# A change to a kernel

A Trainium2 kernel in Tile. Each change is traced through the code before it is run; then its result is given, and at the end why.

## The reference

~~~python
import numpy as np
import jax
import jax.numpy as jnp
def _softmax(x, axis=-1):
    return jax.nn.softmax(x, axis=axis)
def _gelu(x):
    return jax.nn.gelu(x, approximate=True)
def _silu(x):
    return jax.nn.silu(x)
def _sigmoid(x):
    return jax.nn.sigmoid(x)
def _layernorm(x, axis=-1, eps=1e-05):
    m = jnp.mean(x, axis=axis, keepdims=True)
    v = jnp.var(x, axis=axis, keepdims=True)
    return (x - m) / jnp.sqrt(v + eps)
def _scatter_add(tgt, idx, src, axis=0):
    return tgt.at[idx].add(src)
def _segment_sum(src, seg, n):
    return jax.ops.segment_sum(src, seg, n)
kernel_name = 'mk_gnn_resnorm_d1_gnn_r16_4ca5b6'
def setup_inputs(seed: int=0):
    np.random.seed(seed)
    _w = jnp.asarray
    def _rec_inputs():
        import jax
        import jax.numpy as jnp
        _gk = jax.random.key(seed)
        x = -0.0002221 + 1 * jax.random.normal(jax.random.fold_in(_gk, 1), (3125, 768), jnp.float32)
        _s = jax.random.randint(jax.random.fold_in(_gk, 2), (25000,), 0, 3125, jnp.int32)
        _d = jax.random.randint(jax.random.fold_in(_gk, 3), (25000,), 0, 3125, jnp.int32)
        _loop = jnp.arange(3125, dtype=jnp.int32)
        src = jnp.concatenate([_s, _d, _loop])
        dst = jnp.concatenate([_d, _s, _loop])
        _o = jnp.argsort(dst, stable=True)
        src = src[_o]
        dst = dst[_o]
        edge_type_3 = jax.random.randint(jax.random.fold_in(_gk, 12), (53125,), 0, 3, jnp.int32)
        return (x, src, dst, edge_type_3)
    x, src, dst, edge_type_3 = _rec_inputs()
    def _L0_gnn_setup():
        import jax, jax.numpy as jnp
        import numpy as np
        NEG_SLOPE = 0.2
        EPS = 1e-16
        N_NODES = 2048
        N_EDGES = 10000
        DIM = 768
        HEADS1 = 4
        OUT1 = DIM // HEADS1
        HEADS2 = 1
        OUT2 = DIM
        N_REL = 3
        def rgat_conv(x, W, q, k, b, src, dst, etype, heads, out_ch, n_nodes):
            xr = jnp.einsum('nd,rdf->rnf', x, W)
            oi = xr[etype, dst]
            oj = xr[etype, src]
            qi = oi @ q
            kj = oj @ k
            alpha = jax.nn.leaky_relu(qi + kj, NEG_SLOPE)
            m = jax.ops.segment_max(alpha, dst, num_segments=n_nodes)
            e = jnp.exp(alpha - m[dst])
            z = jax.ops.segment_sum(e, dst, num_segments=n_nodes)
            a = e / (z[dst] + EPS)
            msg = (a[:, :, None] * oj.reshape(-1, heads, out_ch)).reshape(-1, heads * out_ch)
            out = jax.ops.segment_sum(msg, dst, num_segments=n_nodes)
            return out + b
        key = jax.random.key(seed)
        ks = jax.random.split(key, 12)
        s = 0.02
        return {'x': jax.random.normal(ks[0], (N_NODES, DIM), dtype=jnp.float32), 'edge_index': jax.random.randint(ks[1], (2, N_EDGES), 0, N_NODES, dtype=jnp.int64), 'edge_type': jax.random.randint(ks[2], (N_EDGES,), 0, N_REL, dtype=jnp.int64), 'W1': jax.random.normal(ks[3], (N_REL, DIM, HEADS1 * OUT1), dtype=jnp.float32) * s, 'q1': jax.random.normal(ks[4], (HEADS1 * OUT1, HEADS1), dtype=jnp.float32) * s, 'k1': jax.random.normal(ks[5], (HEADS1 * OUT1, HEADS1), dtype=jnp.float32) * s, 'b1': jnp.zeros((HEADS1 * OUT1,), dtype=jnp.float32), 'W2': jax.random.normal(ks[6], (N_REL, DIM, HEADS2 * OUT2), dtype=jnp.float32) * s, 'q2': jax.random.normal(ks[7], (HEADS2 * OUT2, HEADS2), dtype=jnp.float32) * s, 'k2': jax.random.normal(ks[8], (HEADS2 * OUT2, HEADS2), dtype=jnp.float32) * s, 'b2': jnp.zeros((HEADS2 * OUT2,), dtype=jnp.float32)}
    _L0_gnn_all = _L0_gnn_setup()
    _L0_gnn_in = {k: v for k, v in _L0_gnn_all.items() if k in ('W1', 'q1', 'k1', 'b1', 'W2', 'q2', 'k2', 'b2')}
    del _L0_gnn_all
    return {'x': x, 'src': src, 'dst': dst, 'edge_type_3': edge_type_3, 'L0_gnn_W1': _L0_gnn_in['W1'], 'L0_gnn_q1': _L0_gnn_in['q1'], 'L0_gnn_k1': _L0_gnn_in['k1'], 'L0_gnn_b1': _L0_gnn_in['b1'], 'L0_gnn_W2': _L0_gnn_in['W2'], 'L0_gnn_q2': _L0_gnn_in['q2'], 'L0_gnn_k2': _L0_gnn_in['k2'], 'L0_gnn_b2': _L0_gnn_in['b2']}
def reference(x, src, dst, edge_type_3, L0_gnn_W1, L0_gnn_q1, L0_gnn_k1, L0_gnn_b1, L0_gnn_W2, L0_gnn_q2, L0_gnn_k2, L0_gnn_b2):
    import jax
    import jax.numpy as jnp
    def _L0_gnn_ref(x, edge_index, edge_type, W1, q1, k1, b1, W2, q2, k2, b2):
        import jax, jax.numpy as jnp
        import numpy as np
        NEG_SLOPE = 0.2
        EPS = 1e-16
        N_NODES = 2048
        N_EDGES = 10000
        DIM = 768
        HEADS1 = 4
        OUT1 = DIM // HEADS1
        HEADS2 = 1
        OUT2 = DIM
        N_REL = 3
        def rgat_conv(x, W, q, k, b, src, dst, etype, heads, out_ch, n_nodes):
            xr = jnp.einsum('nd,rdf->rnf', x, W)
            oi = xr[etype, dst]
            oj = xr[etype, src]
            qi = oi @ q
            kj = oj @ k
            alpha = jax.nn.leaky_relu(qi + kj, NEG_SLOPE)
            m = jax.ops.segment_max(alpha, dst, num_segments=n_nodes)
            e = jnp.exp(alpha - m[dst])
            z = jax.ops.segment_sum(e, dst, num_segments=n_nodes)
            a = e / (z[dst] + EPS)
            msg = (a[:, :, None] * oj.reshape(-1, heads, out_ch)).reshape(-1, heads * out_ch)
            out = jax.ops.segment_sum(msg, dst, num_segments=n_nodes)
            return out + b
        src, dst = (edge_index[0], edge_index[1])
        n = x.shape[0]
        h = rgat_conv(x, W1, q1, k1, b1, src, dst, edge_type, HEADS1, OUT1, n)
        h = jax.nn.elu(h)
        out = rgat_conv(h, W2, q2, k2, b2, src, dst, edge_type, HEADS2, OUT2, n)
        return out
    edge_index = jnp.stack([src, dst])
    x = _layernorm(x + _L0_gnn_ref(x, edge_index, edge_type_3, L0_gnn_W1, L0_gnn_q1, L0_gnn_k1, L0_gnn_b1, L0_gnn_W2, L0_gnn_q2, L0_gnn_k2, L0_gnn_b2), axis=-1)
    return x
_drawn_inputs = setup_inputs
def setup_inputs(seed=0):
    import zlib
    import numpy as np
    out = dict(_drawn_inputs(seed))
    spreads = {'L0_gnn_b1': (0.0, 0.1), 'L0_gnn_b2': (0.0, 0.1)}
    factors = {'L0_gnn_W1': 2.93, 'L0_gnn_q1': 8.0, 'L0_gnn_k1': 8.0, 'L0_gnn_q2': 8.0, 'L0_gnn_k2': 8.0}
    for name, (base, spread) in spreads.items():
        noise = np.random.default_rng([zlib.crc32(name.encode()), seed]).standard_normal(out[name].shape)
        drawn = base * np.exp(spread * noise) if base else spread * noise
        out[name] = jnp.asarray(drawn.astype(out[name].dtype))
    for name, factor in factors.items():
        out[name] = (out[name] * factor).astype(out[name].dtype)
    return out
~~~

## The kernel

This version passes the check below. Parts that the changes do not touch are left out, as marked.

~~~python
from contextlib import ExitStack
import concourse.bass as bass
import concourse.tile as tile
from concourse import mybir
from concourse._compat import with_exitstack
from concourse.masks import make_identity
F32 = mybir.dt.float32
F32R = mybir.dt.float32r
F16 = mybir.dt.float16
BF = mybir.dt.bfloat16
I32 = mybir.dt.int32
AF = mybir.ActivationFunctionType
ALU = mybir.AluOpType
AX = mybir.AxisListType
ENG = mybir.EngineType
PSUM = bass.MemoryType.PSUM
DRAM = bass.MemoryType.DRAM
P = 128
# ... lines 19 to 21 left out
BIG = float(2**100)
NOWHERE = 1 << 13
# ... lines 24 to 35 stand in the diff
    ctx: ExitStack,
    tc: tile.TileContext,
    x: bass.AP,
    src: bass.AP,
# ... lines 40 to 43 left out
):
    nc = tc.nc
    N, D = x.shape
    R = layers[0]["W"].shape[0]
    E = src.shape[0]
    NB = (N + P - 1) // P
    NP = NB * P
    DT = D // P
    HALF = D // 2
    l1, l2 = layers
    H1 = l1["H"]
    F1 = D // H1
    EP = 125
    ET = E // EP
    assert EP * ET == E and D % P == 0 and H1 == 4 and l2["H"] == 1 and R == 3
    RW = D + 4
# ... lines 60 to 77 stand in the diff
    row = keep.tile([P, P], F32, name="frow")
    G.iota(row, pattern=[[1, P]], base=0, channel_multiplier=0, allow_small_or_imprecise_dtypes=True)
    col = keep.tile([P, 1], F32, name="fcol")
    G.iota(col, pattern=[[0, 1]], base=0, channel_multiplier=1, allow_small_or_imprecise_dtypes=True)
# ... lines 82 to 95 stand in the diff
        c = work.tile(shape, F32, name="c3", bufs=2)
        V.tensor_copy(to[0], q)
        V.tensor_sub(c, q, to[0])
        V.tensor_copy(to[1], c)
        c2 = work.tile(shape, F32, name="c3", bufs=2)
        V.tensor_sub(c2, c, to[1])
        V.tensor_copy(to[2], c2)
    class Buffers:
# ... lines 104 to 117 left out
        def go(self):
            while self.waiting and self.spare:
                key = self.waiting.pop(0)
# ... lines 121 to 129 left out
    def prepare(work, bank, wide, half):
        def tile_(dt):
            return work.tile([EP, ET], dt, name="e", bufs=6)
# ... lines 133 to 140 stand in the diff
        V.memset(pad[:, 0:3], 8192.0 * BIG)
        V.memset(pad[:, 3], -BIG)
        V.memset(front, -BIG)
        V.memset(padb, 0.0)
        ones = work.tile([EP, 1], F32, name="ones")
        V.memset(ones, 1.0)
        yield
        def store(to, t):
            G.dma_start(to[FRONT:FRONT + E].rearrange("(p t) -> p t", p=EP), t)
        dB = tile_(F32)
        V.tensor_scalar(dB, di, BIG, None, op0=ALU.mult)
        store(ed_d[1], dB)
# ... lines 153 to 187 stand in the diff
        store(ed_d[3], df)
# ... lines 189 to 208 stand in the diff
        for i in range(DT // 2):
            pt = psum.tile([P, 2, 2 * P], F32, name=f"pt{i}", bufs=2)
# ... lines 211 to 215 left out
    def split_parts(work, pts, w, name="t"):
# ... lines 217 to 281 left out
    def nodes_kq(buf, pre, work, psum, bank, wk, kqs, wH, wL, qq, more, edges_ready):
# ... lines 283 to 318 left out
        def first(i):
# ... lines 320 to 354 left out
        for m in range(1, NCH + 2):
            if m >= NCH:
                place(m - 2, prod.pop(m - 2))
            elif m > 1:
                got[m] = turn(m)
# ... lines 360 to 371 stand in the diff
        if b in first_rows:
            i = rfirst[:, first_rows[b]]
# ... lines 374 to 382 stand in the diff
    a_st = {}
    xs = {}
# ... lines 385 to 397 stand in the diff
        if n < P:
            V.memset(xs[b], 0.0)
        nc.sync.dma_start(xs[b][:n], x[b * P:b * P + n, :])
    def second_weights(r, wH, wL):
        i = slice(r * DT, (r + 1) * DT)
        w = w2_d[r * DT * P:(r + 1) * DT * P, :].rearrange("(i p) (s c f) -> p s i c f", p=P, s=2, c=2)
        for c in range(2):
            for s, o in ((0, wH), (1, wL)):
                nc.scalar.dma_start(o.bitcast(F32)[:, i, c * HW:c * HW + HALF], w[:, s, :, c])
                yield
        V.tensor_copy(wH[:, i, HALF:HW], wkq2[:, i])
        V.tensor_sub(wL[:, i, HALF:HW], wkq2[:, i], wH[:, i, HALF:HW].bitcast(F32))
# ... lines 410 to 416 stand in the diff
            V.memset(t.rearrange("p (h f) -> p h f", h=H1)[:, :, F1:CW], 1.0)
        st = a_st
        def a_window(b):
            s = st[b]
            s["f"] = work.tile([H1 * SL, 3 * P + 1], F32, name="w", bufs=2)
            nc.sync.dma_start(s["f"], at(ed_d, 3, -P - 1, [[P, SL], [0, H1], [1, 3 * P + 1]], start(b, regs)))
# ... lines 423 to 443 stand in the diff
                            op=ALU.is_equal)
        def a_q2(b):
# ... lines 446 to 466 stand in the diff
            s = st[b]
            a = work.tile([P, SL, H1], F32, name="a", bufs=2)
            V.tensor_add(a, s["qe"], kts[b % 3])
            s["al"] = als[b % 2]
            V.scalar_tensor_tensor(s["al"][:, 1:SL + 1, :], a, NEG_SLOPE, a, op0=ALU.mult, op1=ALU.max)
        def a_max(b):
            s = st[b]
            pa = psum.tile([P, 512], F32, name="pa", bufs=1)
# ... lines 475 to 478 left out
        def a_scan(b):
            s = st[b]
            pa, f = s["pa"], s["f"]
            F, B = (share[i][:H1 * SL, b % 2 * HW:b % 2 * HW + n] for i, n in ((7, 3 * P), (8, 2 * P)))
# ... lines 483 to 485 left out
            s["e"] = work.tile([H1 * SL, P], F32, name="e", bufs=2)
            V.tensor_sub(s["e"], pa[:H1 * SL, P:2 * P], B[:, :P])
# ... lines 488 to 498 stand in the diff
        spare = {NB - 2: dict(name="kq2", bufs=1), NB - 1: dict(name="w2hl", bufs=1)}
        def d_turn(b):
            xr = xs.pop(b)
# ... lines 502 to 527 left out
        def d_row(b, r, c):
            po = st.pop(("po", b, r, c))
            if c == 0:
                n_rows.append(b)
            o = rows[len(n_rows) % 3]
            to = o.rearrange("p (h f) -> p h f", h=H1)[:, 2 * c:2 * c + 2, :F1]
            S.copy(to, po[:, :HALF].rearrange("p (h f) -> p h f", h=2))
            if c == 1:
                nc.sync.dma_start(
                    tab1[b * P * R:(b + 1) * P * R, :].rearrange("(p r) f -> p r f", r=R)[:, r, :], o)
        w2 = {}
        kq2 = work.tile([P, 2, D], F32, name="kq2", bufs=1)
        def w_load(i):
            if i == 0:
                for s, name in ((0, "k"), (1, "q")):
                    nc.sync.dma_start(kq2[:, s, :], l2[name].rearrange("f h -> h f").to_broadcast([P, D]))
            r, t = divmod(i, DT)
            w2[i] = share[3][:, :D]
            nc.sync.dma_start(w2[i], l2["W"][r, t * P:(t + 1) * P, :])
        def w_split(i):
# ... lines 548 to 551 left out
            for s in range(2):
                j = work.tile([P, D], BF, name="w2j", bufs=1)
# ... lines 554 to 572 stand in the diff
        def a_loads(b):
            a_load(pre, b)
        def a_loads2(b):
            a_load2(work, b)
        def x_next(b):
            x_load(pre, b)
        GB = NB - 4
# ... lines 580 to 594 stand in the diff
        for n in range(max(ev) + 1):
            for f, b in ev.get(n, ()):
                f(b)
            b, i = divmod(n, 6)
# ... lines 599 to 622 left out
    def phase2(work, psum, wH, wL):
# ... lines 624 to 626 left out
        gs = share
        NG = len(gs)
        rows = [work.tile([P, RW], F32, name=f"r2_{i}", bufs=1) for i in range(3)]
        for t in rows:
            V.memset(t[:, D + 2:D + 3], 1.0)
# ... lines 632 to 643 stand in the diff
        def whole(k):
            return k < 8 and k % 2 == 1
        def high(k):
            b, j = slot(k)
# ... lines 648 to 662 left out
        def low(k):
# ... lines 664 to 738 left out
        def d_row(b, r, c):
# ... lines 740 to 742 left out
            o = s["o"] = rows[(b * R + r) % 3] if c == 0 else s["o"]
            S.copy(o[:, c * HW:c * HW + wd], po[:, :wd])
            if c == 0:
                if r == 0:
# ... lines 747 to 772 stand in the diff
            when(e + 2 + SL, d_q, b)
        for k in range(max(ev) + 1):
            if k < NK:
# ... lines 776 to 787 left out
            for f, a in ev.get(k, []):
                f(*a)
            if k == NK + LAG:
# ... lines 791 to 814 stand in the diff
            s["f"] = work.tile([SL, 3 * P + 1], F32, name="f", bufs=2)
            nc.sync.dma_start(s["f"], at(ed_d, 3, -P - 1, [[P, SL], [1, 3 * P + 1]], r0))
            s["d"] = work.tile([1, CAP], BF, name="d", bufs=2)
            nc.sync.dma_start(s["d"], at(dr_d, 0, 0, [[CAP, 1], [1, CAP]], r0))
        def a_spread(b, i):
            s = blk[b]
            if i == 0:
                s["sT"] = work.tile([P, CAP], BF, name="sT", bufs=1)
# ... lines 823 to 826 left out
        def a_spread2(b, i):
            s = blk[b]
            bc, n = s["bc", i]
# ... lines 830 to 836 stand in the diff
                            op=ALU.is_equal)
        def a_q2(b):
            s = blk[b]
            nq = R * 3
            pq = s["pq"] = psum.tile([P, 512], F32, name="pq", bufs=1)
# ... lines 842 to 844 left out
        def a_q3(b):
            s = blk[b]
            oh = s["oh"]
            V.tensor_mul(oh, oh, s["pq"][:, :SL * R * 3].rearrange("p (j k) -> p j k", j=SL))
            s["qe"] = work.tile([P, SL], F32, name="qe", bufs=2)
            V.tensor_reduce(s["qe"], oh, AX.X, ALU.add)
# ... lines 851 to 859 stand in the diff
            pa = blk[b]["pa"] = psum.tile([P, 512], F32, name="pa", bufs=1)
            for c in range(3):
                T.transpose(pa[:SL, c * P:(c + 1) * P], als[b % 2][:, c:c + SL], ident)
        def a_scan(b):
            s = blk[b]
            pa, f = s["pa"], s["f"]
            F = work.tile([SL, 3 * P], F32, name="F", bufs=1)
# ... lines 867 to 875 left out
        def a_back(b):
            s = blk[b]
            T.transpose(s["pa"][:, 3 * P:3 * P + SL], s["e"], ident[:SL, :SL])
        def a_put(b):
# ... lines 880 to 883 left out
            V.tensor_scalar(s["np"], s["pa"][:, 3 * P:3 * P + SL], -1.0, None, op0=ALU.mult)
        def whole(k):
            return k % 3 == 0 if late(k) else k * WHOLE[0] % WHOLE[1] < WHOLE[0]
# ... lines 887 to 894 stand in the diff
                S.activation(sel, row, AF.Abs, bias=dl[:, b, j:j + 1], scale=-1.0)
                S.activation(sel, sel, AF.Relu, bias=p, scale=blk[b]["np"][:, j:j + 1])
# ... lines 897 to 901 left out
            (G if late(k) else V).tensor_scalar(sel, row, dl[:, b, j:j + 1], None, op0=ALU.is_equal)
            st[k] = [sel, H]
# ... lines 904 to 916 stand in the diff
            acc = blk[b]["acc"]
            for i, a in enumerate(parts):
# ... lines 919 to 943 left out
        def e_low(b):
            s = blk[b]
            sd = s["sd"]
            V.reciprocal(sd, sd)
            s["low"] = work.tile([P, 1], F32, name="low", bufs=2)
# ... lines 949 to 970 stand in the diff
                when(e + LAG + 20, x_load3, b + len(xbs))
            for d, f in ((1, e_y), (2, e_n), (5, e_sd), (6, e_low), (8, e_out)):
                when(e + LAG + d, f, b)
# ... lines 974 to 984 left out
    with tc.manual_schedule():
        with tc.tile_pool(name="share", bufs=1) as pool:
            share = [pool.tile([P, RW], F32, name=f"share{i}") for i in range(9)]
            two = pall.rearrange("p b j h -> p (b j h)")
            xbs = [t[:, :D] for t in share] + [two[:, i * D:(i + 1) * D] for i in range(2)]
            with tc.tile_pool(name="wbuf", bufs=1) as wbuf:
                wH = wbuf.tile([P, R * DT, D + 2], F32R, name="wH")
                wL = wbuf.tile([P, R * DT, D + 2], F32R, name="wL")
                with tc.tile_pool(name="pre", bufs=1) as pre:
                    qq = pre.tile([P, NB, H1, R], F32, name="qq")
                    with tc.tile_pool(name="work0", bufs=1) as work, tc.tile_pool(
                        name="psum0", bufs=1, space=PSUM
                    ) as psum:
                        bank = psum.tile([P, 512], F32, name="bank")
                        bits = prepare(work, bank, share[8], share[6].bitcast(BF))
                        def more(n):
                            for _ in range(n):
                                next(bits, None)
                        buf = Buffers()
                        more(1)
# ... lines 1005 to 1012 stand in the diff
                    with tc.tile_pool(name="work1", bufs=1) as work, tc.tile_pool(
                        name="psum1", bufs=1, space=PSUM
                    ) as psum:
                        phase1(pre, work, psum, wH, wL, qq)
                with tc.tile_pool(name="work2", bufs=1) as work, tc.tile_pool(name="psum2", bufs=1, space=PSUM) as psum:
                    phase2(work, psum, wH, wL)
            with tc.tile_pool(name="work3", bufs=1) as work, tc.tile_pool(name="psum3", bufs=1, space=PSUM) as psum:
                phase3(work, psum)
    return nc.values_load(flag, min_val=0, max_val=1 << 24)
# ... lines 1022 to 1031 left out
):
    nc = tc.nc
    N, D = x.shape
    R = layers[0]["W"].shape[0]
    E = src.shape[0]
    NB = (N + P - 1) // P
    NP = NB * P
    DT = D // P
    HALF = D // 2
    EP = 125
    ET = E // EP
    assert EP * ET == E and D % P == 0
    NS = (E + NB * P) // P + 1
# ... lines 1045 to 1047 left out
    dram = ctx.enter_context(tc.tile_pool(name="dram", bufs=1, space=DRAM))
    const = ctx.enter_context(tc.tile_pool(name="const", bufs=1))
    wpool = ctx.enter_context(tc.tile_pool(name="wpool", bufs=1))
    ident = const.tile([P, P], F32, name="ident")
# ... lines 1052 to 1057 left out
    col = const.tile([P, 1], F32, name="col")
    nc.gpsimd.iota(col, pattern=[[0, 1]], base=0, channel_multiplier=1,
                   allow_small_or_imprecise_dtypes=True)
    rec = const.tile([P, NS, 4], I32, name="rec")
    dl = const.tile([P, NS], F32, name="dl")
    first = const.tile([P, NS], F32, name="first")
# ... lines 1064 to 1094 left out
    def table_rows(ly, work):
        H = ly["H"]
        F = D // H
        rows = [work.tile([P, D + 2 * H], F32, name=f"row{i}", bufs=1) for i in range(3)]
# ... lines 1099 to 1101 left out
    def dense(ly, block, w, rows, tab, qtab, work, psum, before=None):
        H = ly["H"]
        F = D // H
        CW = HALF + H
        RW = D + 2 * H
        HC = max(H // 2, 1)
        n_rows = 0
        ahead = []
        for b in range(NB):
# ... lines 1111 to 1121 left out
            for r in range(R):
                o = rows[n_rows % 3]
                n_rows += 1
                for c in range(2):
# ... lines 1126 to 1129 left out
                    if H == 1:
                        to, feats = o[:, c * HALF:(c + 1) * HALF], po[:, :HALF]
                    else:
                        to = o[:, c * HC * (F + 1):(c + 1) * HC * (F + 1)].rearrange(
# ... lines 1134 to 1143 left out
    def count_edges(prep):
# ... lines 1145 to 1154 left out
        blk = prep.tile([EP, ET], I32, name="blk")
        nc.vector.tensor_single_scalar(blk, dsti, 7, op=ALU.logical_shift_right)
# ... lines 1157 to 1161 left out
        oh = prep.tile([EP, NB, ET], BF, name="oh")
# ... lines 1163 to 1172 left out
        cnt = prep.tile([EP, NB], F16, name="cnt")
# ... lines 1174 to 1176 left out
        ones = prep.tile([EP, P], F16, name="ones")
# ... lines 1178 to 1180 left out
        pc = psum.tile([P, 2, 64], F32, name="pc", bufs=1)
# ... lines 1182 to 1192 left out
        base = prep.tile([EP, NB], F32, name="base")
# ... lines 1194 to 1199 left out
        pi = prep.tile([EP, ET], I32, name="pi")
# ... lines 1201 to 1204 left out
        nc.vector.tensor_single_scalar(hi, pi, 7, op=ALU.logical_shift_right)
        to = prep.tile([EP, ET], I32, name="to")
        nc.vector.scalar_tensor_tensor(to, lo, float(NS), hi, op0=ALU.mult, op1=ALU.add)
# ... lines 1208 to 1220 left out
        last = prep.tile([P, NS], F32, name="last")
# ... lines 1222 to 1231 left out
        nc.vector.scalar_tensor_tensor(last, sb, float(P), last, op0=ALU.mult, op1=ALU.add)
        nc.vector.tensor_scalar(dest, last, col, None, op0=ALU.add)
        return scattered
    def read_slots(prep, psum, scattered):
        i = nc.gpsimd.dma_start(rec, rec_d.rearrange("(p k) c -> p k c", k=NS))
        whole = mybir.DependencyInfo(mybir.DependencyClass.Sync, mybir.DependencyReason.DATA)
        for j in scattered:
            tc.add_manual_dep(i.ins, j.name, whole, reason="every record is in place")
# ... lines 1240 to 1245 left out
            dr = prep.tile([P, P], BF, name="dr", bufs=2)
# ... lines 1247 to 1250 left out
    def edges(ly, tab, qtab, agg, work, psum):
        H = ly["H"]
        F = D // H
        RW = D + 2 * H
        AW = D + H if H > 1 else RW
# ... lines 1256 to 1260 left out
        st = {}
# ... lines 1262 to 1275 left out
            sT = work.tile([P, P], F32, name="sT", bufs=6)
# ... lines 1277 to 1284 left out
            pa = psum.tile([P, H, P], F32, name="pa", bufs=2)
# ... lines 1286 to 1294 left out
            nc.vector.tensor_reduce(tm, s["pa"], AX.X, ALU.max)
# ... lines 1296 to 1307 left out
            nc.tensor.matmul(pm, s["sT"], s["m"], start=True, stop=True)
# ... lines 1309 to 1351 left out
        def store(k):
            i = nc.gpsimd.indirect_dma_start(out=agg, out_offset=_index(dest[:, k:k + 1]), in_=st.pop(k)["acc"],
                                             in_offset=None, bounds_check=NP - 1, oob_is_err=False)
            if k < NS - stages[-1][1]:
                tc.declare_no_dep(i.ins, group=ly["name"], reason="each block is stored once")
            tc.add_to_no_dep_group(ly["name"], i.ins)
# ... lines 1358 to 1383 left out
        RW = D + 2 * ly["H"]
# ... lines 1385 to 1388 left out
    tab2, qtab2, agg2 = tables(2, l2)
# ... lines 1390 to 1418 left out
            low = work.tile([P, D], F32, name="low", bufs=2)
# ... lines 1420 to 1450 left out
            low = work.tile([P, 1], F32, name="low")
# ... lines 1452 to 1484 left out
~~~

## The check

Each version is built for the chip and then run in the instruction-level simulator with its race detector on. The run must end, and the outputs must be finite and agree with the reference within bounds. A version can fail by a data race, a semaphore race, a deadlock, NaN or inf, wrong values, a read of memory that it has not written, or a refusal by the build. The simulator fills memory that was never written with NaN and refuses most reads of bytes that still belong to an earlier tile. Tile gives a tile its slot at its first write; tiles of one tag take their slots in the order in which the code first writes them, while other ready work may be reordered; a deadlock over slots is found when the kernel is built.

## Change 1, to the kernel above

~~~diff
--- before.py
+++ after.py
@@ -24,12 +24,11 @@
 GRP = 8
 def _index(ap):
     return bass.IndirectOffsetOnAxis(ap=ap, axis=0)
-SL = 18
+SL = 17
 CAP = SL * P
-SLL = 9
+SLF = 14
 FRONT = 256
-BACK = CAP + 256
-PART = 6
+BACK = CAP + P + 256
 WHOLE = (13, 25)
 @with_exitstack
 def kernel_body(
@@ -60,18 +59,19 @@
     HW = RW // 2
     CW = F1 + 1
     LL = FRONT + E + BACK
-    NK = (NB - 1) * SL + SLL
+    NK = (NB - 1) * SL + SLF
     V, S, G, T = nc.vector, nc.scalar, nc.gpsimd, nc.tensor
     OOB = float(1 << 20)
     dram = ctx.enter_context(tc.tile_pool(name="fdram", bufs=1, space=DRAM))
     keep = ctx.enter_context(tc.tile_pool(name="keep", bufs=1))
-    first_rows = {0: 0, 1: 1, 2: 2, NB - 1: 3}
+    first_rows = {0: 0, 1: 1, 2: 2}
     ed_d = dram.tile([4, LL], F32, name="ed_d")
     dr_d = dram.tile([1, LL], BF, name="dr_d")
     tab1 = dram.tile([NP * R, RW], F32, name="ftab1")
-    tab2 = dram.tile([NP * R, RW], F32, name="ftab2")
+    tab2 = dram.tile([(NP + P) * R, RW], F32, name="ftab2")
     kt1 = dram.tile([NP * R, 4], F32, name="kt1")
-    xb_d = dram.tile([NP, D], F32, name="xb_d")
+    xb_d = dram.tile([NP + P, D], F32, name="xb_d")
+    q1_d = dram.tile([NP + P, H1 * R * 3], BF, name="q1_d")
     w2_d = dram.tile([R * DT * P, 2 * D], F32, name="w2_d")
     ident = keep.tile([P, P], F32, name="fident")
     make_identity(nc, ident)
@@ -82,14 +82,22 @@
     rel3 = keep.tile([P, R, 3], F32, name="rel3")
     for r in range(R):
         V.memset(rel3[:, r, :], float(r))
-    starts = keep.tile([1, 32], I32, name="starts")
+    starts = keep.tile([1, 3, 32], I32, name="starts")
+    V.memset(starts, 0)
+    n_all = keep.tile([P, NB + 1], F32, name="n_all")
+    V.memset(n_all, 0.0)
+    s_all = keep.tile([P, NB + 1], F32, name="s_all")
+    V.memset(s_all, 0.0)
+    cols = keep.tile([P, NB + 1], F32, name="cols")
+    V.tensor_copy(cols[:, 0:1], col)
+    bad = keep.tile([1, 2], F32, name="bad")
+    oidx = keep.tile([P, 1], I32, name="oidx")
     flag = keep.tile([1, 1], I32, name="flag")
     ridx = keep.tile([P, NB, SL], I32, name="ridx")
     rfirst = keep.tile([P, len(first_rows), SL], I32, name="rfirst")
-    dl = keep.tile([P, NB, SL], F32, name="fdl")
+    dl = keep.tile([P, NB, SL + 1], F32, name="fdl")
     rel = keep.tile([P, NB, SL], F32, name="rel")
     pall = keep.tile([P, NB, SL, H1], F32, name="pall")
-    q1s = keep.tile([P, NB, H1, R, 3], BF, name="q1s")
     q2s = keep.tile([P, NB, R, 3], BF, name="q2s")
     wkq2 = keep.tile([P, R * DT, 2], F32, name="wkq2")
     def split3(to, q, work, shape):
@@ -133,8 +141,7 @@
         di, si, ti = tile_(I32), tile_(I32), tile_(I32)
         for t, a in ((di, dst), (si, src), (ti, etype)):
             nc.scalar.dma_start(t, a.rearrange("(p t) -> p t", p=EP))
-        cnt = work.tile([EP, 32], F32, name="cnt")
-        V.memset(cnt, 0.0)
+        cnt = work.tile([EP, 2], F32, name="cnt")
         pad = work.tile([P, 4, BACK // P], F32, name="pad")
         padb = work.tile([P, BACK // P], BF, name="padb")
         front = work.tile([P, 4, FRONT // P], F32, name="front")
@@ -153,35 +160,36 @@
         for a, lo_, n in ((front, 0, FRONT), (pad, FRONT + E, BACK)):
             G.dma_start(ed_d[:, lo_:lo_ + n].rearrange("r (p k) -> p r k", p=P), a)
             G.dma_start(dr_d[0, lo_:lo_ + n].rearrange("(p k) -> p k", p=P), padb[:, :n // P])
-        blk = tile_(I32)
-        V.tensor_single_scalar(blk, di, 7, op=ALU.logical_shift_right)
-        bb, junk, dr = (half[:EP, i * ET:(i + 1) * ET] for i in range(3))
-        V.tensor_copy(bb, blk)
-        for b in range(NB + 1):
-            V.tensor_scalar(junk, bb, float(b), 0.0, op0=ALU.is_lt, op1=ALU.add, accum_out=cnt[:, b:b + 1])
-            yield
-            if b == 10:
-                win = wide[:EP, :ET + P]
-                c = ed_d[1:2, FRONT:FRONT + 1]
-                G.dma_start(win, bass.AP(tensor=c.tensor, offset=c.offset, ap=[[ET, EP], [1, ET + P]]))
-                rx = tile_(F32)
-                V.scalar_tensor_tensor(rx, si, float(R), ti, op0=ALU.mult, op1=ALU.add)
-                store(ed_d[0], rx)
-                yield
-                tf = tile_(F32)
-                V.tensor_copy(tf, ti)
-                store(ed_d[2], tf)
-                yield
-                V.tensor_single_scalar(di, di, P - 1, op=ALU.bitwise_and)
-                V.tensor_copy(dr, di)
-                store(dr_d[0], dr)
-                yield
+        yield
+        yield
+        rx = tile_(F32)
+        V.scalar_tensor_tensor(rx, si, float(R), ti, op0=ALU.mult, op1=ALU.add)
+        store(ed_d[0], rx)
+        yield
+        win = wide[:EP, :ET + P]
+        c = ed_d[1:2, FRONT:FRONT + 1]
+        G.dma_start(win, bass.AP(tensor=c.tensor, offset=c.offset, ap=[[ET, EP], [1, ET + P]]))
+        yield
+        tf = tile_(F32)
+        V.tensor_copy(tf, ti)
+        store(ed_d[2], tf)
+        yield
+        yield
+        dr = half[:EP, :ET]
+        V.tensor_single_scalar(di, di, P - 1, op=ALU.bitwise_and)
+        V.tensor_copy(dr, di)
+        store(dr_d[0], dr)
+        yield
+        yield
+        yield
         junk = tile_(F32)
         V.tensor_tensor(junk, dB, win[:, 1:ET + 1], op=ALU.is_gt)
-        V.tensor_reduce(cnt[:, 30:31], junk, AX.X, ALU.add)
+        V.tensor_reduce(cnt[:, 0:1], junk, AX.X, ALU.add)
+        yield
         yield
         V.tensor_tensor(junk, dB, win[:, P:ET + P], op=ALU.is_equal)
-        V.tensor_reduce(cnt[:, 31:32], junk, AX.X, ALU.add)
+        V.tensor_reduce(cnt[:, 1:2], junk, AX.X, ALU.add)
+        yield
         yield
         df = tile_(F32)
         V.tensor_sub(df, dB, win[:, 1:ET + 1])
@@ -189,20 +197,8 @@
         yield
         yield
         pc = bank[:, :2 * P]
-        T.matmul(pc[:1, :32], ones, cnt, start=True, stop=True)
-        cf = work.tile([1, 32], F32, name="cf")
-        V.tensor_copy(cf, pc[:1, :32])
-        V.tensor_copy(starts, cf)
-        yield
-        big = work.tile([1, 32], F32, name="big")
-        V.tensor_sub(big[:, :NB], cf[:, 1:NB + 1], cf[:, 0:NB])
-        V.tensor_scalar(big[:, :NB - 1], big[:, :NB - 1], float(CAP), None, op0=ALU.is_gt)
-        V.tensor_scalar(big[:, NB - 1:NB], big[:, NB - 1:NB], float(SLL * P), None, op0=ALU.is_gt)
-        V.tensor_copy(big[:, 30:32], cf[:, 30:32])
-        V.memset(big[:, NB:30], 0.0)
-        tot = work.tile([1, 1], F32, name="tot")
-        V.tensor_reduce(tot, big, AX.X, ALU.add)
-        V.tensor_copy(flag, tot)
+        T.matmul(pc[:1, :2], ones, cnt, start=True, stop=True)
+        V.tensor_copy(bad, pc[:1, :2])
         yield
     def transposes(psum, blocks):
         pts = []
@@ -360,12 +356,18 @@
             fill(fills[m])
             if 0 <= m - 1 < NCH:
                 prod[m - 1] = product(m - 1, got[m - 1])
-            more(3)
+            more(1)
             if m == NCH - 3:
                 edges_ready()
                 x_load(pre, 1)
         yield
-    ends = {min((b + 1) * SL, NK) - 1 for b in range(NB)}
+    def base(b):
+        return SLF + (b - 1) * SL if b else 0
+    def slots(b):
+        return SL if b else SLF
+    def slot(k):
+        return divmod(k - SLF + SL, SL) if k >= SLF else (0, k)
+    ends = {base(b) + slots(b) - 1 for b in range(NB)}
     regs = {}
     def gather_rows(to, tab, b, j):
         i = ridx[:, b]
@@ -374,9 +376,15 @@
         G.indirect_dma_start(out=to, out_offset=None, in_=tab, in_offset=_index(i[:, j:j + 1]),
                              bounds_check=NP * R - 1, oob_is_err=False)
     def start(b, into):
+        if b == 0:
+            return 0
         if b not in into:
-            into[b] = nc.sync.value_load(starts[0:1, b:b + 1], min_val=0, max_val=E)
+            into[b] = nc.sync.value_load(starts[0:1, 0, b:b + 1], min_val=0, max_val=E)
         return into[b]
+    def nodes(b, t):
+        if b == 0:
+            return t[0:P]
+        return t[bass.ds(nc.sync.value_load(starts[0:1, 1, b:b + 1], min_val=0, max_val=N), P)]
     def at(t, rw, off, ap, s):
         c = t[rw:rw + 1, bass.ds(s + (FRONT + off), 1)]
         return bass.AP(tensor=c.tensor, offset=c.offset, ap=ap)
@@ -385,13 +393,15 @@
     def a_load(pre, b):
         s = a_st[b] = {}
         r0 = start(b, regs)
-        s["T"] = pre.tile([3 * SL, P], F32, name="T", bufs=2)
-        nc.sync.dma_start(s["T"], at(ed_d, 0, 0, [[LL, 3], [P, SL], [1, P]], r0))
+        s["T"] = pre.tile([3 * (SL + 1), P], F32, name="T", bufs=2)
+        nc.sync.dma_start(s["T"], at(ed_d, 0, 0, [[LL, 3], [P, SL + 1], [1, P]], r0))
     def a_load2(work, b):
         s = a_st[b]
         r0 = start(b, regs)
         s["sT"] = work.tile([P, CAP], BF, name="sT", bufs=2)
         nc.sync.dma_start(s["sT"], at(dr_d, 0, 0, [[0, P], [1, CAP]], r0))
+        s["q"] = work.tile([P, H1 * R * 3], BF, name="q1", bufs=2)
+        nc.sync.dma_start(s["q"], nodes(b, q1_d))
     def x_load(pre, b):
         n = min(P, N - b * P)
         xs[b] = pre.tile([P, D], F32, name="xr", bufs=1)
@@ -410,7 +420,7 @@
     def phase1(pre, work, psum, wH, wL, qq):
         kts = [work.tile([P, SL, H1], F32, name=f"kt{i}", bufs=1) for i in range(3)]
         als = [work.tile([P, SL + 2, H1], F32, name=f"al{i}", bufs=1) for i in range(2)]
-        for t in als:
+        for t in als + kts:
             V.memset(t, 0.0)
         rows = share[:3]
         for t in rows:
@@ -423,21 +433,59 @@
         def a_index(b):
             s = st[b]
             pT = s["pi"] = psum.tile([P, 512], F32, name="pT", bufs=1)
-            T.transpose(pT[:, :3 * SL], s["T"], ident[:3 * SL, :3 * SL])
+            n = 3 * (SL + 1)
+            T.transpose(pT[:, :n], s["T"], ident[:n, :n])
         def a_index2(b):
             pT = st[b]["pi"]
-            V.tensor_scalar(dl[:, b, :], pT[:, SL:2 * SL], 1.0 / BIG, -float(P * b), op0=ALU.mult, op1=ALU.add)
+            c = SL + 1
+            V.tensor_scalar(dl[:, b, :], pT[:, c:2 * c], 1.0 / BIG, n_all[:, b:b + 1], op0=ALU.mult,
+                            op1=ALU.subtract)
             inv = work.tile([P, SL], F32, name="inv", bufs=2)
-            V.tensor_scalar(inv, dl[:, b, :], float(P), OOB, op0=ALU.is_ge, op1=ALU.mult)
+            V.tensor_scalar(inv, dl[:, b, :SL], float(P), OOB, op0=ALU.is_ge, op1=ALU.mult)
             V.tensor_add(ridx[:, b, :], pT[:, 0:SL], inv)
             if b in first_rows:
                 V.tensor_scalar(rfirst[:, first_rows[b], :], ridx[:, b, :], NP * R - 1, None, op0=ALU.min)
-            V.tensor_copy(rel[:, b, :], pT[:, 2 * SL:3 * SL])
+            V.tensor_copy(rel[:, b, :], pT[:, 2 * c:2 * c + SL])
+            s = st[b]
+            s["lim"] = work.tile([P, 1], F32, name="lim", bufs=2)
+            V.tensor_scalar(s["lim"], n_all[:, b:b + 1], float(P), float(N), op0=ALU.add, op1=ALU.min)
+        def a_next(b):
+            s = st[b]
+            pT = s["pi"]
+            T.matmul(pT[:, 64:65], ident[0:1, 0:1].to_broadcast([1, P]), dl[0:1, b, slots(b):slots(b) + 1],
+                     start=True, stop=True)
+            n, m = (n_all[:, b + c:b + c + 1] for c in (0, 1))
+            V.tensor_scalar(m, pT[:, 64:65], n, s["lim"], op0=ALU.add, op1=ALU.min)
+            own = work.tile([P, 1], F32, name="own", bufs=2)
+            V.tensor_sub(own, m, n)
+            s["cnt"] = work.tile([P, 1], F32, name="cnt", bufs=2)
+            junk = work.tile([P, SL], F32, name="inv", bufs=2)
+            V.tensor_scalar(junk, dl[:, b, :SL], own, 0.0, op0=ALU.is_lt, op1=ALU.add, accum_out=s["cnt"])
+        def a_next2(b):
+            s = st[b]
+            pT = s["pi"]
+            T.matmul(pT[:, 66:67], rel3[:, 1, 0:1].to_broadcast([P, P]), s["cnt"], start=True, stop=True)
+            c, m = (slice(b + i, b + i + 1) for i in (0, 1))
+            V.tensor_scalar(s_all[:, m], pT[:, 66:67], s_all[:, c], float(E), op0=ALU.add, op1=ALU.min)
+            V.tensor_copy(starts[0:1, 0, m], s_all[0:1, m])
+            V.tensor_copy(starts[0:1, 1, m], n_all[0:1, m])
+            low = work.tile([P, 1], I32, name="low", bufs=2)
+            V.tensor_scalar(low, n_all[:, m], col, None, op0=ALU.add)
+            V.tensor_single_scalar(low, low, P - 1, op=ALU.bitwise_and)
+            V.tensor_copy(cols[:, m], low)
+        def a_last():
+            V.tensor_scalar(oidx, n_all[:, NB - 1:NB], col, None, op0=ALU.add)
+            V.tensor_scalar(starts[0:1, 2, :NB], n_all[0:1, :NB], float(N - P), None, op0=ALU.min)
+            more = work.tile([1, 2], F32, name="more", bufs=1)
+            V.tensor_single_scalar(more[:, 0:1], n_all[0:1, NB:NB + 1], float(N), op=ALU.is_lt)
+            V.tensor_single_scalar(more[:, 1:2], n_all[0:1, NB - 2:NB - 1], float(N - P), op=ALU.is_gt)
+            V.tensor_add(bad, bad, more)
+            V.tensor_add(flag, bad[:, 0:1], bad[:, 1:2])
         def a_gather(b, j):
             gather_rows(kts[b % 3][:, j, :], kt1, b, j)
         def a_q(b):
             s = st[b]
-            V.tensor_scalar(s["sT"], s["sT"], col, None, op0=ALU.is_equal)
+            V.tensor_scalar(s["sT"], s["sT"], cols[:, b:b + 1], None, op0=ALU.is_equal)
             s["oh"] = work.tile([P, SL, R * 3], F32, name="oh", bufs=2)
             V.tensor_tensor(s["oh"], rel[:, b, :, None].to_broadcast([P, SL, R * 3]),
                             rel3.rearrange("p r s -> p (r s)")[:, None, :].to_broadcast([P, SL, R * 3]),
@@ -446,21 +494,22 @@
             s = st[b]
             pq = psum.tile([P, 2, 512], F32, name="pq", bufs=1)
             nq = H1 * R * 3
-            hs = SL // 2
+            hs = (SL + 1) // 2
             for j in range(SL):
                 T.matmul(pq[:, j // hs, (j % hs) * nq:(j % hs + 1) * nq], s["sT"][:, j * P:(j + 1) * P],
-                         q1s[:, b].rearrange("p h r s -> p (h r s)"), start=True, stop=True)
+                         s["q"], start=True, stop=True)
             s["pq"] = pq
         def a_q3(b):
             s = st[b]
             pq = s["pq"]
             nq = H1 * R * 3
-            hs = SL // 2
+            hs = (SL + 1) // 2
             tq = work.tile([P, SL, H1, R * 3], F32, name="tq", bufs=1)
             for c in range(2):
-                V.tensor_tensor(tq[:, c * hs:(c + 1) * hs],
-                                pq[:, c, :hs * nq].rearrange("p (j h k) -> p j h k", j=hs, h=H1),
-                                s["oh"][:, c * hs:(c + 1) * hs, None, :].to_broadcast([P, hs, H1, R * 3]), op=ALU.mult)
+                n = min(hs, SL - c * hs)
+                V.tensor_tensor(tq[:, c * hs:c * hs + n],
+                                pq[:, c, :n * nq].rearrange("p (j h k) -> p j h k", j=n, h=H1),
+                                s["oh"][:, c * hs:c * hs + n, None, :].to_broadcast([P, n, H1, R * 3]), op=ALU.mult)
             s["qe"] = work.tile([P, SL, H1], F32, name="qe", bufs=2)
             V.tensor_reduce(s["qe"], tq, AX.X, ALU.add)
         def a_alpha(b):
@@ -488,11 +537,9 @@
             S.activation(s["e"], s["e"], AF.Exp)
         def a_back(b):
             s = st[b]
-            pT = s["pT"] = psum.tile([P, 512], F32, name="pT", bufs=1)
-            T.transpose(pT[:, :H1 * SL], s["e"], ident[:H1 * SL, :H1 * SL])
+            T.transpose(s["pa"][:, 3 * P:3 * P + H1 * SL], s["e"], ident[:H1 * SL, :H1 * SL])
         def a_put(b):
-            pT = st.pop(b)["pT"]
-            V.tensor_copy(pall[:, b].rearrange("p j h -> p (j h)"), pT[:, :H1 * SL])
+            V.tensor_copy(pall[:, b].rearrange("p j h -> p (j h)"), st.pop(b)["pa"][:, 3 * P:3 * P + H1 * SL])
         xt = {}
         b2r = share[5][:, :D]
         nc.sync.dma_start(b2r, l2["b"][None, :].to_broadcast([P, D]))
@@ -554,19 +601,21 @@
                 V.scalar_tensor_tensor(j, w, 1.0, kq2[:, s, :], op0=ALU.mult, op1=ALU.mult,
                                        accum_out=wkq2[:, i, s:s + 1])
             nc.sync.dma_start(w2_d[i * P:(i + 1) * P, :].rearrange("p (s f) -> p s f", s=2), hl.bitcast(F32))
-        def slots(b):
-            return SLL if b == NB - 1 else SL
         a_index(0)
         a_index2(0)
-        for j in range(SL):
+        for j in range(SLF):
             a_gather(0, j)
-        for b in range(2):
-            a_load2(work, b)
+        a_next(0)
+        a_next2(0)
+        a_load(pre, 1)
+        q1s = work.tile([P, NB, H1 * R, 3], BF, name="q1s", bufs=1)
+        split3([q1s[:, :, :, i] for i in range(3)], qq.rearrange("p b h r -> p b (h r)"), work, [P, NB, H1 * R])
+        nc.sync.dma_start(q1_d[:NP, :].rearrange("(b p) k -> p b k", p=P), q1s.rearrange("p b k s -> p b (k s)"))
         d_turn(1)
         d_split(1)
         x_load(pre, 2)
-        to = [q1s.rearrange("p b h r s -> p b (h r) s")[:, :, :, i] for i in range(3)]
-        split3(to, qq.rearrange("p b h r -> p b (h r)"), work, [P, NB, H1 * R])
+        for b in range(2):
+            a_load2(work, b)
         def a_gathers(b):
             for j in range(slots(b)):
                 a_gather(b, j)
@@ -580,15 +629,18 @@
         groups = [(b, r, c) for b in range(1, GB) for r in range(R) for c in range(2)]
         groups += [(b, r, c) for r in range(R) for b in range(GB, NB) for c in range(2)]
         ev = {}
-        steps = ((-9, a_loads), (-9, a_loads2), (-6, a_index), (-5, a_index2), (-5, a_gathers), (1, a_q), (2, a_q2),
+        chain = ((-6, a_index), (-6, a_index2), (-5, a_gathers), (-5, a_next), (-4, a_next2))
+        for b in range(1, NB):
+            for d, f in chain:
+                ev.setdefault(6 * b + d + (b == 1), []).append((f, b))
+        steps = ((-10, a_loads), (-9, a_loads2), (1, a_q), (2, a_q2),
                  (2, a_window), (3, a_q3), (4, a_alpha), (5, a_max), (6, a_scan), (7, a_back), (8, a_put))
-        last = ((-14, a_loads), (-9, a_loads2), (-9, a_index), (-8, a_index2), (-8, a_gathers), (-4, a_q), (-3, a_q2),
-                (-3, a_window), (-2, a_q3), (-1, a_alpha), (0, a_max), (1, a_scan), (2, a_back), (3, a_put))
-        for b in [*reversed(range(NB - 1)), NB - 1]:
-            for d, f in steps if b < NB - 1 else last:
-                d += 2 * (d >= 4 and b < 8)
+        for b in reversed(range(NB)):
+            for d, f in steps:
+                d += 2 * (d >= 4 and b < 8) + (b == 2 and d == -10)
                 if 6 * b + d >= 0:
                     ev.setdefault(6 * b + d, []).append((f, b))
+        ev[6 * NB - 10].append((lambda b: a_last(), 0))
         for b in range(2, GB + 1):
             for d, f, o in ((-8, d_turn, 0), (-7, d_split, 0), (-7, x_next, 1)):
                 ev.setdefault(6 * b + d, []).append((f, b + o))
@@ -632,12 +684,8 @@
             V.memset(t[:, D + 3:], 0.0)
         st = {}
         blk = {}
-        order = [NB - 1, *range(NB - 1)]
-        ends2 = {SLL + i * SL - 1 for i in range(NB)}
-        def slot(k):
-            if k < SLL:
-                return NB - 1, k
-            return divmod(k - SLL, SL)
+        order = range(NB)
+        ends2 = ends
         def gather(k):
             b, j = slot(k)
             gather_rows(gs[k % NG], tab1, b, j)
@@ -747,26 +795,25 @@
                     s["q"] = work.tile([P, R], F32, name="q2", bufs=2)
                 V.tensor_copy(s["q"][:, r:r + 1], po[:, HALF + 1:HW])
             else:
-                nc.sync.dma_start(
-                    tab2[b * P * R:(b + 1) * P * R, :].rearrange("(p r) f -> p r f", r=R)[:, r, :], o)
+                nc.sync.dma_start(nodes(b, tab2.rearrange("(n r) f -> n r f", r=R))[:, r, :], o)
         def d_q(b):
             split3([q2s[:, b, :, i] for i in range(3)], blk[b]["q"], work, [P, R])
         ev = {}
         def when(k, f, *a):
             ev.setdefault(k, []).append((f, a))
         LAG = 8
-        first = SLL + LAG - 1
+        first = SLF + LAG - 1
         for d, f in ((0, e_h), (1, e_t), (1, e_s), (1, e_s2)):
             when(first + d, f, order[0])
         for i, b in enumerate(order):
-            e = SLL + i * SL + LAG
+            e = SLF + i * SL + LAG
             if i > 0:
                 for d, f in ((0, e_y), (1, e_x), (2, e_h), (3, e_t), (4, e_s), (4, e_s2)):
                     when(e + d, f, b)
             e += 6
-            for m in range(SL):
+            for m in range(6 * R):
                 rc = divmod(m // 3, 2)
-                k = e + m if i else first + 2 + m * (SL + 5) // SL
+                k = e + m * SL // (6 * R) if i else first + 2 + m * (SL + 6) // (6 * R)
                 when(k, d_part, b, *rc, m % 3)
                 if m % 3 == 2:
                     when(k + 1, d_row, b, *rc)
@@ -791,24 +838,25 @@
                 for b in range(len(xbs)):
                     x_load3(b)
     def x_load3(b):
-        nc.sync.dma_start(xbs[b % len(xbs)], xb_d[b * P:(b + 1) * P, :])
+        nc.sync.dma_start(xbs[b % len(xbs)], nodes(b, xb_d))
     def phase3(work, psum):
         for i in range(2):
             xbs.append(work.tile([P, D], F32, name=f"xb3_{i}", bufs=1))
             x_load3(len(xbs) - 1)
-        NT = 6
-        PS = SL // PART
-        gs = [work.tile([P, PART, RW], F32, name=f"G{i}", bufs=1) for i in range(NT)]
+        NG = 36
+        gs = work.tile([P, NG, RW], F32, name="G", bufs=1)
         als = [work.tile([P, SL + 2], F32, name=f"al2_{i}", bufs=1) for i in range(2)]
         for t in als:
             V.memset(t, 0.0)
         blk = {}
         st = {}
+        whole_dep = mybir.DependencyInfo(mybir.DependencyClass.Sync, mybir.DependencyReason.DATA)
+        stored = []
         one = work.tile([1, P], BF, name="one", bufs=1)
         V.memset(one, 1.0)
         def gather(k):
-            b, j = divmod(k, SL)
-            gather_rows(gs[k // PART % NT][:, k % PART, :], tab2, b, j)
+            b, j = slot(k)
+            gather_rows(gs[:, k % NG, :], tab2, b, j)
         def a_load(b):
             s = blk[b] = {}
             r0 = start(b, regs)
@@ -830,7 +878,7 @@
             S.copy(s["sT"][:, 4 * i * P:4 * i * P + n], bc[:, :n])
         def a_q(b):
             s = blk[b]
-            V.tensor_scalar(s["sT"], s["sT"], col, None, op0=ALU.is_equal)
+            V.tensor_scalar(s["sT"], s["sT"], cols[:, b:b + 1], None, op0=ALU.is_equal)
             s["oh"] = work.tile([P, SL, R * 3], F32, name="oh", bufs=2)
             V.tensor_tensor(s["oh"], rel[:, b, :, None].to_broadcast([P, SL, R * 3]),
                             rel3.rearrange("p r s -> p (r s)")[:, None, :].to_broadcast([P, SL, R * 3]),
@@ -851,9 +899,14 @@
         def a_alpha(b):
             s = blk[b]
             a = work.tile([P, SL], F32, name="a", bufs=2)
-            for i in range(PS):
-                k = b * PS + i
-                V.tensor_add(a[:, i * PART:(i + 1) * PART], s["qe"][:, i * PART:(i + 1) * PART], gs[k % NT][:, :, HALF])
+            i = 0
+            while i < slots(b):
+                c = (base(b) + i) % NG
+                n = min(slots(b) - i, NG - c)
+                V.tensor_add(a[:, i:i + n], s["qe"][:, i:i + n], gs[:, c:c + n, HALF])
+                i += n
+            if i < SL:
+                V.tensor_copy(a[:, i:], s["qe"][:, i:])
             al = als[b % 2]
             V.scalar_tensor_tensor(al[:, 1:SL + 1], a, NEG_SLOPE, a, op0=ALU.mult, op1=ALU.max)
         def a_turn(b):
@@ -887,8 +940,8 @@
         def late(k):
             return k >= NK - SL
         def high(k):
-            b, j = divmod(k, SL)
-            g = gs[k // PART % NT][:, k % PART, :]
+            b, j = slot(k)
+            g = gs[:, k % NG, :]
             p = blk[b]["p"][:, j:j + 1]
             if whole(k):
                 sel = work.tile([P, P], F32, name="selp", bufs=4)
@@ -904,13 +957,13 @@
         def low(k):
             if whole(k):
                 return
-            b, j = divmod(k, SL)
-            g = gs[k // PART % NT][:, k % PART, :]
+            b, j = slot(k)
+            g = gs[:, k % NG, :]
             L = work.tile([P, RW], F32R, name="L", bufs=3)
             V.scalar_tensor_tensor(L, g, blk[b]["p"][:, j:j + 1], st[k][1].bitcast(F32), op0=ALU.mult, op1=ALU.subtract)
             st[k].append(L)
         def sums(k):
-            b, j = divmod(k, SL)
+            b, j = slot(k)
             sel, *parts = st.pop(k)
             if j == 0:
                 blk[b]["acc"] = psum.tile([P, 2, 512], F32, name="acc", bufs=2)
@@ -949,22 +1002,31 @@
             V.scalar_tensor_tensor(s["low"], s["mv"][:, 0:1], -1.0, sd, op0=ALU.mult, op1=ALU.mult)
         def e_out(b):
             s = blk[b]
-            n = min(P, N - b * P)
             y = s["y"]
             S.activation(y, y, AF.Identity, bias=s["low"], scale=s["sd"])
-            nc.sync.dma_start(out[b * P:b * P + n, :], y[:n])
+            if b == NB - 1:
+                i = G.indirect_dma_start(out=out, out_offset=_index(oidx), in_=y, in_offset=None, bounds_check=N - 1,
+                                         oob_is_err=False)
+            elif b == 0:
+                i = nc.sync.dma_start(out[0:P, :], y)
+            else:
+                n = nc.sync.value_load(starts[0:1, 2, b:b + 1], min_val=0, max_val=N - P)
+                i = nc.sync.dma_start(out[bass.ds(n, P), :], y)
+            if b > 0:
+                tc.add_manual_dep(i.ins, stored[-1].name, whole_dep, reason="the next group's rows go over this one's")
+            stored.append(i.ins)
         ev = {}
         def when(k, f, *a):
             ev.setdefault(k, []).append((f, a))
         LAG = SL + 11
         for b in range(NB):
-            when(max(b * SL - 12, 0), a_load, b)
+            when(max(base(b) - 12, 0), a_load, b)
             for i in range(5):
-                when(max(b * SL - 4, 2) + 2 * i, a_spread, b, i)
-                when(max(b * SL - 4, 2) + 1 + 2 * i, a_spread2, b, i)
+                when(max(base(b) - 4, 2) + 2 * i, a_spread, b, i)
+                when(max(base(b) - 4, 2) + 1 + 2 * i, a_spread2, b, i)
             for d, f in ((10, a_q), (11, a_q2), (12, a_q3)):
-                when(max(b * SL - 4, 2) + d, f, b)
-            e = min((b + 1) * SL, NK)
+                when(max(base(b) - 4, 2) + d, f, b)
+            e = base(b) + slots(b)
             for d, f in ((2, a_alpha), (3, a_turn), (4, a_scan), (5, a_exp), (6, a_back), (7, a_put)):
                 when(e + d, f, b)
             if b + len(xbs) < NB:
@@ -1005,8 +1067,7 @@
                         wk, kqs = (work.tile([P, DT, P], F32R, name=n) for n in ("wk", "kqs"))
                         def edges_ready():
                             more(100)
-                            for b in range(2):
-                                a_load(pre, b)
+                            a_load(pre, 0)
                         turns = nodes_kq(buf, pre, work, psum, bank, wk, kqs, wH, wL, qq, more, edges_ready)
                         weights_kq(buf, work, psum, bank, wk, kqs, wH, wL, next(turns), more)
                         next(turns)
~~~

### Trace

1. The diff in order, with N=3125, E=53125, R=3, NB=25, NP=3200, RW=772.
 - Constants: SL 18→17, so CAP=2176. SLF=14 replaces SLL, BACK=2560, PART is gone.
 - NK=24·17+14=422. `first_rows` loses block 24. `tab2` has (NP+P)·R rows, `xb_d` and the new `q1_d` have NP+P rows.
 - keep: `starts` [1,3,32], `n_all`, `s_all`, `cols`, `bad`, `oidx`, `dl` with SL+1 columns; `q1s` leaves keep.
 - prepare: per-block counts removed, `cnt` [EP,2], the load of `win` moved behind the store of rx; `more(1)`.
 - `base`, `slots`, `slot`, `ends`; `start` and `nodes` with value_load.
 - a_load: T [54,P]. a_load2: new tag q1. `kts` zeroed.
 - a_index2, a_next, a_next2, a_last: PSUM tile pT columns 64 and 66.
 - a_q2/a_q3 halves of 9 and 8; a_back into pa columns 384..451.
 - phase1 prologue and `ev`; phase2 order and `tab2` address.
 - phase3: one `G` tile of 36 rows, `e_out` with overlapping rows.

2. prepare. Tag "e", bufs=6: di, si, ti, dB, rx, tf are six. The seventh, `junk`, is first written after `V.tensor_copy(dr, di)`, the last use of di; the eighth, df, after si was consumed by rx. No slot cycle. `cnt` columns 0 and 1 are both written by tensor_reduce before the matmul over `cnt`, and `bad` is filled from `pc[:1, :2]`. The fewer steps of `more` still suffice, since the per-block counts with their yields are gone; `more(100)` in edges_ready would run any that were left. Closed.

3. Does the dynamic grouping cover all nodes? Block b starts at node n_b, edge s_b. `dl[0:1, b, slots(b)]` is the first edge after the window, so m = min(its node, n+128, N). Mean degree is 1+16=17. Block 0: 14·128=1792 edges, about 105 nodes. Later windows hold 2176 edges, about 127 complete nodes, capped at 128. With about 126.7 per block, n_24 is near 3018 and n_25 reaches 3125 with some margin; otherwise `more` raises the flag. Closed as an estimate.

4. Order of the chain. a_next2(b-1) is at 6(b-1)-4 = 6b-10, and a_loads(b) also at 6b-10; chain events are appended first, so `starts[0:1, 0, b]` is traced before `start(b)`. For b=2 the writer a_next2(1) is at 6-4+1=3, and a_loads(2) is shifted to 3, followed by a_loads2(2) at 3. For b=24, a_next2 is at 140, a_last is appended to 140 afterwards, and n_all[25] was written at 139. Closed.

5. Slots in phase1. pT has one buffer: a_index(b) at 6b-6 comes after a_next2(b-1) at 6b-10; a_back no longer takes it. Tag q1, bufs=2: a_load2(b+2) at 6b+3 follows a_q2(b) at 6b+2. pa: a_put(b) at 6b+8 against a_max(b+1) at 6b+11; across the shift, a_put(7) is at 52 and a_max(8) at 53. 384+68=452 columns fit the bank. No cycle.

6. Operands. The single-column matmuls use start=True, which clears bits and not data, as the Trainium skill's PSUM page states, and nothing accumulates there. In a_next the two pointer scalars, n and `lim`, are both F32, so of the same dtype as the VectorE page asks, and only one tensor is in PSUM. `low` is I32 before bitwise_and. a_q3: 9 slots in bank 0, 8 in bank 1, 9·36=324 columns. Legal.

7. Unwritten slots. Block 0 gathers 14 of 17 slots; kts[0][14..16] are zeroed by the new memset. In phase3 a_alpha copies qe for i≥14. `q1_d[:NP]` is written whole; reads reach n_24+127≈3145<3200. `xb_d` is read over the same range; its writer is among left-out lines.

8. Overlapping writes. Block b writes tab2 nodes n_b..n_b+127 and block b+1 overwrites the tail not owned. tab2 is a DRAM tile, so Tile orders these writes. For `out`, `add_manual_dep` from each store to the preceding one orders them. Block 24 scatters with bounds_check N-1. Closed.

9. Space: G is 36·772·4=111168 bytes, the same as 6·6·772·4. Nothing grows there.

10. Phase2 timing: m=17 gives k=e+16, d_row at e+17, and d_q at (e-6)+... is based on the already advanced e, so e+2+17=e+19. After d_row. Closed.

11. Which rows of tab2 can be read in phase3? gather_rows takes `rfirst` for blocks 0, 1, 2, whatever the table. There `V.tensor_scalar(rfirst[...], ridx[:, b, :], NP * R - 1, None, op0=ALU.min)` turns every out-of-block slot into row 9599, that is node 3199. Before the change tab2 was written at `b * P * R:(b + 1) * P * R` for all 25 blocks, so row 9599 was written. Now the only printed writer is `nodes(b, tab2...)`, reaching node n_24+127. Since n_1≈105, n_24 ≤ 105+23·128=3049 and the last written node is at most about 3176. Node 3199 is never written by the printed lines; the last 24 nodes or more lie outside.

12. Does a slot of blocks 0–2 really go out of block? Block 0 gathers only 1792 edges, about 105 nodes: no. Blocks 1 and 2 gather 2176 edges each, and 128 nodes have 128·17=2176 edges on average, standard deviation near 45. The window passes node n_b+127 in about half of such cases, so at least one of the two does with roughly three chances in four. Then `dl >= 128`, inv=2^20, and rfirst=9599. bounds_check NP·R-1=9599 admits it, so the row is fetched, not skipped.

13. What follows? The simulator holds NaN in the unwritten DRAM row, and the gather for `gs[:, k % NG, :]` reads it. tab1 in phase2 is safe: d_row of phase1 writes it for whole blocks.

14. Forecast. Chain, slots, stores and space close on the printed lines. The fault met first is the clamped gather of tab2's never-written row 9599, dependent on the drawn degrees of blocks 1 and 2 but likely; it shows as NaN on the way, at the first phase3 gather or alpha. If neither block overruns 128 nodes, the version passes.

Verdict before the run: it produces NaN or inf (chance of passing: 40 in 100).

### Result

The version produced NaN or inf.

~~~text
NonfiniteError: ftab2_63 has 24704 nan elements, 25% of the runs that the gather moves
~~~

## Trying a fix

Steps 11 to 13 found this. The 24704 NaN elements of `ftab2_63` are 32 whole rows of RW = 772, a quarter of a 128-row gather: slots clamped to the unwritten row 9599. The clamp must name a written row; N * R - 1 = 9374 is the largest real index.

~~~diff
--- before.py
+++ after.py
@@ -445,5 +445,5 @@
             V.tensor_add(ridx[:, b, :], pT[:, 0:SL], inv)
             if b in first_rows:
-                V.tensor_scalar(rfirst[:, first_rows[b], :], ridx[:, b, :], NP * R - 1, None, op0=ALU.min)
+                V.tensor_scalar(rfirst[:, first_rows[b], :], ridx[:, b, :], N * R - 1, None, op0=ALU.min)
             V.tensor_copy(rel[:, b, :], pT[:, 2 * c:2 * c + SL])
             s = st[b]
~~~

Every real index is at most 9374, so the new minimum changes only out-of-block slots. Node 3124 lies in the last group whenever the groups cover all nodes, and `tab1` and likely `kt1` hold its rows too. Later blocks skip such slots, after blocks 0 to 2 have filled all 36 rows of `G`. No space or count changes. The remaining risk is a hidden second fault: the overlapping `out` stores, the tail rows of a group, or the coverage estimate. Chance of passing: 77 in 100.

The patched version passed the check.

The run confirms that no gather reads an unwritten row of `tab2` any more, and that the outputs agree; on a chip the patched version was not run. It cures the fault and gives up nothing of the change. "The clamp must name a written row" holds, but writing row 9599 would also do. "Node 3124 lies in the last group" holds: n_24 is at most 24·128=3072, so it cannot lie in group 23. That `kt1` holds the rows was a guess at left-out lines.

## Why change 1 failed

The rule, from the check, is that memory is written before it is read, even where the value fetched goes unused: a clamp keeps an index inside the table, not inside its written rows. Before the change `tab2[b * P * R:(b + 1) * P * R, :]` over 25 blocks wrote every row. On a chip the gather would fetch leftover DRAM bytes: harmless if finite and moderate, harmful if NaN or inf.

The trace in hindsight. Steps 11 and 12 decided it: row 9599, no printed writer, and out-of-block slots in blocks 1 or 2. The result settles step 12's doubt: the overrun occurred. Step 11 is off by one: "the last 24 nodes or more"; with its own bound of 3176, nodes 3177 to 3199 are at least 23. Step 14 named the first phase3 gather or alpha; the message stops at the gather itself. Step 3's group sizes were an estimate, and step 7 left the writer of `xb_d` to left-out lines; the patched version passed with both unchanged. No second fault showed.

To carry over. When a change alters which rows of a table are written, recheck every row that its gathers can read, clamp indices included, and find the line that writes that row in the new layout.
